# A change to a kernel

A Trainium2 kernel in Tile. Each change is traced through the code before it is run; then its result is given, and at the end why.

## The inputs

From the reference program:

~~~python
kernel_name = 'mk_flamingo_gated_d1_seqx_r4_b3d528'
~~~

The reference program's inputs, by name, type and shape:

~~~text
x: float32 [4, 512, 256]
ctx_1024: float32 [4, 512, 256]
g_xattn: float32 [1]
g_ffn: float32 [1]
L0_xattn_W_kv: float32 [256, 512]
L0_xattn_W_q: float32 [256, 256]
L0_xattn_W_proj: float32 [256, 256]
L0_xattn_b_proj: float32 [256]
L0_ffn_gate_w: float32 [8, 256]
L0_ffn_w_up: float32 [8, 768, 256]
L0_ffn_w_down: float32 [8, 256, 384]
L0_ffn_sg_gate: float32 [384, 256]
L0_ffn_sg_up: float32 [384, 256]
L0_ffn_sg_down: float32 [256, 384]
~~~

## The kernel

This version passes the check below.

~~~python
from contextlib import ExitStack
from itertools import islice
import concourse.bass as bass
import concourse.tile as tile
from concourse import mybir
from concourse.masks import make_identity
from concourse._compat import with_exitstack
F32 = mybir.dt.float32
FR = mybir.dt.float32r
BF = mybir.dt.bfloat16
I32 = mybir.dt.int32
U32 = mybir.dt.uint32
AF = mybir.ActivationFunctionType
ALU = mybir.AluOpType
AX = mybir.AxisListType
ENG = mybir.EngineType
PSUM = bass.MemoryType.PSUM
DRAM = bass.MemoryType.DRAM
P = 128
B, S, D = 4, 512, 256
H, HD = 16, 16
NT = S // P
GH = 4
NG = H // GH
E, F = 8, 384
N = B * S
RG = N + P
ROWS = E * RG + P
NSLOT = (2 * N) // P + E - 1
HT = S // 2
NB = {"mx": 3, "st": 2, "av": 1, "ms": 2}
LEAD = 24
STG = 5
RC = (0,)
RH = (0,)
TAIL = [2, 0, 2, 2, 2, 2, 1, 0, 0, 0, 0, 0, 1, 1, 1, 1, 1, 1, 0, 1, 1]
TURN = 3
LNB = 4
WARM = 60
D_POW, D_XN, D_LO, D_RK, D_MT, D_AVS, D_FIN, D_SIDE, D_LT, RATE = 2, 1, 3, 4, 2, 3, 5, 6, 2, 1.4
FEW = (2 * N) // P + E // 2
@with_exitstack
def kernel_body(
    ctx: ExitStack,
    tc: tile.TileContext,
    x: bass.AP,
    memT: bass.AP,
    g_x: bass.AP,
    g_f: bass.AP,
    wkv: bass.AP,
    wq: bass.AP,
    wp: bass.AP,
    bp: bass.AP,
    gateT: bass.AP,
    upT: bass.AP,
    dnT: bass.AP,
    sguT: bass.AP,
    sdT: bass.AP,
    out: bass.AP,
):
    nc = tc.nc
    class InOrder:
        def __init__(self, eng):
            self.eng = eng
        def __getattr__(self, name):
            f = getattr(self.eng, name)
            def call(*a, **k):
                i = f(*a, **k)
                tc.keep_in_program_order(i)
                return i
            return call
    tensor, scalar, vector = InOrder(nc.tensor), nc.scalar, nc.vector
    acts, vecs, gps = InOrder(nc.scalar), InOrder(nc.vector), InOrder(nc.gpsimd)
    const = ctx.enter_context(tc.tile_pool(name="const", bufs=1))
    dram = ctx.enter_context(tc.tile_pool(name="dram", bufs=1, space=DRAM))
    psum = ctx.enter_context(tc.tile_pool(name="psum", bufs=2, space=PSUM))
    def bank(tag, name):
        return psum.tile([P, 512], F32, tag=tag, name=name, bufs=NB[tag])
    def split(hi, lo, src, spare=None):
        if spare is not None:
            scalar.copy(spare, src)
        scalar.copy(hi, src)
        if spare is not None:
            nc.gpsimd.tensor_tensor(lo, spare, hi.bitcast(F32), ALU.subtract)
        else:
            vector.tensor_tensor(lo, src, hi.bitcast(F32), ALU.subtract)
    def part(hi, lo, src, eng, act=None):
        (act or scalar).copy(hi, src)
        eng.tensor_tensor(lo, src, hi.bitcast(F32), ALU.subtract)
    def mm3(ps, lh, ll, rh, rl, n, pause=0):
        k = 0
        for c in range(n):
            for a, r in ((lh, rh), (lh, rl), (ll, rh)):
                tensor.matmul(ps, a(c), r(c), start=(k == 0), stop=(k == 3 * n - 1))
                k += 1
                if pause and k % pause == 0 and k < 3 * n:
                    yield True
    def run(*gens):
        for g in gens:
            for _ in g:
                pass
    def chain(*gens):
        for g in gens:
            yield from g
    def idle(n):
        for _ in range(n):
            yield
    shx = ctx.enter_context(ExitStack())
    shp = shx.enter_context(tc.tile_pool(name="shp", bufs=1, side="right"))
    late = ExitStack()
    lp1 = late.enter_context(tc.tile_pool(name="lp1", bufs=1, side="right"))
    att = ExitStack()
    aw = att.enter_context(tc.tile_pool(name="aw", bufs=1))
    ap2 = att.enter_context(tc.tile_pool(name="ap2", bufs=2))
    ident = const.tile([P, P], F32, name="ident")
    make_identity(nc, ident)
    mhalf = const.tile([P, 1], F32, name="mhalf")
    nc.gpsimd.memset(mhalf, -0.5)
    WU = 2 * 2 * F
    WD = 3 * D
    sh = shp.tile([P, WU + WD], FR, name="sh")
    sl = shp.tile([P, WU + WD], FR, name="sl")
    wh = aw.tile([P, 2, 3 * D], FR, name="wh")
    wl = aw.tile([P, 2, 3 * D], FR, name="wl")
    ph = lp1.tile([P, 2, D], FR, name="ph")
    pl = lp1.tile([P, 2, D], FR, name="pl")
    gh = lp1.tile([P, 2, E], FR, name="gh")
    gl = lp1.tile([P, 2, E], FR, name="gl")
    tg = const.tile([P, 2], F32, name="tg")
    tgx = tg[:, 0:1]
    tgf = tg[:, 1:2]
    tgb = lp1.tile([P, D], F32, name="tgb")
    meta = const.tile([1, 2 * NSLOT + 1], I32, name="meta")
    rows_d = dram.tile([ROWS, 2], F32, name="rows_d")
    xn_d = dram.tile([RG, D], F32, name="xn_d")
    xt_d = [dram.tile([P, 2, 2, S], F32, name=f"xt_d{b}") for b in range(B)]
    x1_d = [dram.tile([P, NT, D], F32, name=f"x1_d{b}") for b in range(B)]
    state, early = {}, {}
    xin, cin, xtt, attns, dds = {}, {}, {}, {}, {}
    scatters = []
    wait = mybir.DependencyInfo(mybir.DependencyClass.Sync, mybir.DependencyReason.DATA)
    def load_x(b):
        xt = lp1.tile([P, NT, D], F32, tag="xt", name=f"xt_{b}", bufs=3)
        for i in range(2):
            InOrder(nc.sync).dma_start(
                out=xt[:, 2 * i : 2 * i + 2, :], in_=x[b, i * HT : (i + 1) * HT].rearrange("(t p) d -> p t d", p=P)
            )
        xin[b] = xt
    def load_c(b):
        ch = aw.tile([P, 2, S], FR, tag="ch", name=f"ch_{b}")
        cl = aw.tile([P, 2, S], FR, tag="cl", name=f"cl_{b}")
        ct = aw.tile([P, 2, S], F32, tag="ct", name=f"ct_{b}")
        InOrder(nc.sync).dma_start(out=ct, in_=memT[b].rearrange("(c p) n -> p c n", p=P))
        cin[b] = ch, cl, ct
    def load_w(src, nm, eng=None):
        w = src.shape[1]
        st = ap2.tile([P, 2, D], F32, tag="spare", name=f"w_{nm}", bufs=3)
        InOrder(eng or nc.sync).dma_start(out=st[:, :, :w], in_=src.rearrange("(c p) f -> p c f", p=P))
        return st[:, :, :w]
    def moments(xs, nm):
        st = lp1.tile([P, NT, 6], F32, tag="ln_st", name=f"lnst_{nm}", bufs=2)
        mv = lp1.tile([P, NT, 2], F32, tag="ln_mv", name=f"lnmv_{nm}", bufs=LNB)
        for t in range(NT):
            vecs.bn_stats(st[:, t, :], xs(t))
            if t:
                vecs.bn_aggr(mv[:, t - 1, :], st[:, t - 1, :])
            yield
        vecs.bn_aggr(mv[:, NT - 1, :], st[:, NT - 1, :])
        y = lp1.tile([P, NT], F32, tag="ln_y", name=f"lny_{nm}", bufs=LNB)
        gps.tensor_scalar(y, mv[:, :, 1], 1e-5, None, ALU.add)
        gps.tensor_tensor(y, y, mhalf.to_broadcast([P, NT]), ALU.pow)
        h = lp1.tile([P, NT], F32, tag="ln_h", name=f"lnh_{nm}", bufs=LNB)
        gps.tensor_tensor(h, mv[:, :, 0], y, ALU.mult)
        gps.tensor_scalar(h, h, -1.0, None, ALU.mult)
        early[nm] = h, y
    def layernorm(xs, outs, nm, vec, pool):
        st = lp1.tile([P, NT, 6], F32, tag="ln_st", name=f"lnst_{nm}", bufs=2)
        mv = lp1.tile([P, NT, 2], F32, tag="ln_mv", name=f"lnmv_{nm}", bufs=LNB)
        for t in range(NT):
            vec.bn_stats(st[:, t, :], xs(t))
            vec.bn_aggr(mv[:, t, :], st[:, t, :])
        y = lp1.tile([P, NT], F32, tag="ln_y", name=f"lny_{nm}", bufs=LNB)
        pool.tensor_scalar(y, mv[:, :, 1], 1e-5, None, ALU.add)
        pool.tensor_tensor(y, y, mhalf.to_broadcast([P, NT]), ALU.pow)
        yield
        for t in range(NT):
            vec.tensor_scalar(outs(t), xs(t), mv[:, t, 0:1], y[:, t : t + 1], ALU.subtract, ALU.mult)
    def spare(nm, on):
        return ap2.tile([P, S], F32, tag="spare", name=f"spare_{nm}", bufs=3) if on else None
    def halves_of(hi, lo, src, nm, relief):
        if relief:
            sp = spare(nm, True)
            acts.copy(sp, src)
            acts.copy(hi, src)
            nc.gpsimd.tensor_tensor(lo, sp, hi.bitcast(F32), ALU.subtract)
            yield
        else:
            acts.copy(hi, src)
            yield True
            vecs.tensor_tensor(lo, src, hi.bitcast(F32), ALU.subtract)
    def transposed(src, hi, lo, nm, paced=True):
        for c in range(2):
            ps = bank("ms", f"tp_{nm}_{c}")
            for t in range(NT):
                tensor.transpose(ps[:, t * P : (t + 1) * P], src(t, c), ident)
            if paced:
                yield from halves_of(hi[:, c, :], lo[:, c, :], ps, f"{nm}_{c}", c in RC)
            else:
                split(hi[:, c, :], lo[:, c, :], ps)
                yield
    vext, qst, kst = [], [], []
    for i in range(2):
        vext.append(aw.tile([P, NT, H, 32], F32, name=f"vext{i}"))
    for i in range(3):
        qst.append(aw.tile([P, 2, 2, S], FR, name=f"qst{i}"))
        kst.append(aw.tile([P, 2, S], FR, name=f"kst{i}"))
    def fill_stacks(i, eng):
        eng.memset(qst[i].bitcast(F32), 0.0)
        eng.memset(kst[i].bitcast(F32), 1.0)
    def fill_vext(i):
        gps.memset(vext[i][:, :, :, HD:32], 0.0)
        gps.memset(vext[i][:, :, :, HD : HD + 1], 1.0)
    def prep_c(b):
        ch, cl, ct = cin[b]
        for c in range(2):
            part(ch[:, c], cl[:, c], ct[:, c], nc.gpsimd, acts)
            yield
    def shift(b):
        gps.tensor_tensor(xin[b], xin[b], tgb.unsqueeze(1).to_broadcast([P, NT, D]), ALU.add)
    def norm(xs, outs, nm):
        if nm not in early:
            yield from moments(xs, nm)
            yield D_POW
        h, y = early[nm]
        for t in range(NT):
            acts.activation(outs(t), xs(t), AF.Identity, bias=h[:, t : t + 1], scale=y[:, t : t + 1])
            yield
        yield D_XN
    def prep_x(b):
        xt = xin[b]
        xn = aw.tile([P, NT, D], F32, tag="xn", name=f"xn_{b}")
        yield from norm(lambda t: xt[:, t, :], lambda t: xn[:, t, :], f"a{b}")
        nc.gpsimd.tensor_tensor(xt, xt, tgb.unsqueeze(1).to_broadcast([P, NT, D]), ALU.add)
        th = aw.tile([P, 2, S], FR, tag="th", name=f"th_{b}")
        tl = aw.tile([P, 2, S], FR, tag="tl", name=f"tl_{b}")
        xtt[b] = th, tl
        yield from transposed(lambda t, c: xn[:, t, c * P : (c + 1) * P], th, tl, f"x{b}")
        yield D_LO
    def values(b):
        ch, cl, _ = cin[b]
        for t in range(NT):
            ps = bank("ms", f"v_{b}_{t}")
            yield from mm3(
                ps[:, 0:D],
                lambda c: ch[:, c, t * P : (t + 1) * P],
                lambda c: cl[:, c, t * P : (t + 1) * P],
                lambda c: wh[:, c, 2 * D : 3 * D],
                lambda c: wl[:, c, 2 * D : 3 * D],
                2,
                3,
            )
            acts.copy(vext[b % 2][:, t, :, 0:HD], ps[:, 0:D].rearrange("p (h d) -> p h d", d=HD))
            yield
    def heads(n, sides=(1, 0), pinned=None, queue=None):
        b, j = n // 2, n % 2
        for side in sides:
            hi, lo = cin[b][:2] if side else xtt[b]
            ps = bank("ms" if n else "st", f"p_{n}_{side}")
            c0 = side * D + j * P
            yield from mm3(
                ps,
                lambda c: wh[:, c, c0 : c0 + P],
                lambda c: wl[:, c, c0 : c0 + P],
                lambda c: hi[:, c, :],
                lambda c: lo[:, c, :],
                2,
                2,
            )
            hl = ap2.tile([P, 2, S], FR, tag="hl", name=f"hl_{n}_{side}")
            if pinned:
                part(hl[:, 0, :], hl[:, 1, :], ps, *pinned)
            else:
                yield from halves_of(hl[:, 0, :], hl[:, 1, :], ps, f"h{n}_{side}", n > 1 and side in RH)
            dd = dram.tile([8, 48, S], F32, name=f"dd_{n}_{side}")
            dds[n, side] = dd
            for k, o in ((0, 0), (1, 0), (2, 1)) if side == 0 else ((0, 0), (2, 0), (1, 1)):
                (queue or nc.sync).dma_start(out=dd[:, k * HD : (k + 1) * HD], in_=hl[:, o, :].bitcast(F32))
            yield
    def stack(gg, sides=(1, 0), queue=None):
        n, o = gg // 2, GH * (gg % 2)
        q = qst[gg % 3].bitcast(F32)
        k = kst[gg % 3].bitcast(F32)
        for side in sides:
            src = dds[n, side][o : o + GH].rearrange("(i t) r n -> t r i n", t=2)
            for t in range(2):
                r = slice(64 * t, 64 * t + 48)
                (queue or nc.sync).dma_start(out=k[r] if side else q[r, :, t, :], in_=src[t])
    def maxima(groups):
        def finish(gg, mx):
            mps = bank("ms", f"mt_{gg}")
            tensor.transpose(mps[0 : GH * NT, 0:P], mx.rearrange("p h t -> p (h t)"), ident)
            mt = ap2.tile([GH * NT, P], FR, tag="mt", name=f"mtn_{gg}")
            acts.activation(mt, mps[0 : GH * NT, 0:P], AF.Copy, scale=-1.0)
            nc.sync.dma_start(out=qst[gg % 3].bitcast(F32)[P - 1 : P], in_=mt.bitcast(F32))
        prev = None
        for gg in groups:
            q, k = qst[gg % 3], kst[gg % 3]
            mx = ap2.tile([P, GH, NT], F32, tag="mx", name=f"mx_{gg}")
            for i in range(GH):
                for t in range(NT):
                    if prev is not None and (i, t) == (0, D_MT):
                        finish(*prev)
                        prev = None
                    ps = bank("mx", f"s_{gg}_{i}_{t}")
                    tensor.matmul(
                        ps,
                        q[0 : P - 1, i // 2, i % 2, t * P : (t + 1) * P],
                        k[0 : P - 1, i // 2, :],
                        start=True,
                        stop=True,
                    )
                    vecs.tensor_reduce(mx[:, i, t : t + 1], ps, AX.X, ALU.max)
                    yield
            prev = (gg, mx)
        for _ in range(D_MT):
            yield
        finish(*prev)
    def exact(gg):
        b, g = gg // NG, gg % NG
        q, k = qst[gg % 3], kst[gg % 3]
        if g == 0:
            attns[b] = lp1.tile([P, NT, D], F32, tag="attn", name=f"attn_{b}")
        av = None
        def avs(kt, et):
            for i in range(GH):
                tensor.matmul(
                    av[32 * i : 32 * i + 32, :],
                    vext[b % 2][:, kt, GH * g + i, :],
                    et[:, i, :],
                    start=(kt == 0),
                    stop=(kt == NT - 1),
                )
        prev = None
        for kt in range(NT):
            et = ap2.tile([P, GH, S], F32, tag="et", name=f"et_{gg}_{kt}")
            for i in range(GH):
                u = NT * kt + i
                if gg > 0 and u == D_AVS:
                    state["avs"]()
                if gg > 0 and u == D_FIN:
                    state["fin"]()
                more = gg == B * NG - 1 or (gg == B * NG - 2 and kt >= 2)
                ps = bank("mx" if more and i % 2 else "st", f"st_{gg}_{kt}_{i}")
                tensor.matmul(
                    ps, k[:, i // 2, kt * P : (kt + 1) * P], q[:, i // 2, i % 2, :], start=True, stop=True
                )
                acts.activation(et[:, i, :], ps, AF.Exp, scale=0.25)
                if i == 1:
                    if kt > 0:
                        if kt == 1:
                            av = bank("av", f"av_{gg}")
                        avs(kt - 1, prev)
                    elif gg > 0:
                        state["av"]()
                yield
            prev = et
        def last_av():
            avs(NT - 1, prev)
        def copy_av():
            av_s = ap2.tile([P, S], F32, tag="avs", name=f"avs_{gg}")
            acts.copy(av_s, av)
            state["av_s"] = av_s
        def fin():
            attn = attns[b]
            av_s = state["av_s"]
            ps = bank("ms", f"avt_{gg}")
            for t in range(NT):
                tensor.transpose(ps[:, t * P : (t + 1) * P], av_s[:, t * P : (t + 1) * P], ident)
            pv = ps.rearrange("p (n d) -> p n d", d=32)
            rc = ap2.tile([P, NT * GH], F32, tag="rc", name=f"rc_{gg}")
            vecs.reciprocal(rc, pv[:, :, HD])
            vecs.tensor_tensor(
                attn[:, :, g * 64 : (g + 1) * 64].rearrange("p t (h d) -> p t h d", d=HD),
                pv[:, :, 0:HD].rearrange("p (t h) d -> p t h d", t=NT),
                rc.rearrange("p (t h) -> p t h", t=NT).unsqueeze(3).to_broadcast([P, NT, GH, HD]),
                ALU.mult,
            )
        state["av"] = last_av
        state["avs"] = copy_av
        state["fin"] = fin
    def post(b):
        relief = b < B - 1
        acts_, vecs_ = (acts, vecs) if relief else (scalar, vector)
        attn = attns[b]
        x1 = xin[b]
        ah = lp1.tile([P, 2, S], FR, tag="ah", name=f"ah_{b}")
        al = lp1.tile([P, 2, S], FR, tag="al", name=f"al_{b}")
        yield from transposed(lambda t, c: attn[:, t, c * P : (c + 1) * P], ah, al, f"o{b}", relief)
        yield D_LO
        for t in range(NT):
            ps = bank("ms", f"o_{b}_{t}")
            yield from mm3(
                ps[:, 0:D],
                lambda c: ah[:, c, t * P : (t + 1) * P],
                lambda c: al[:, c, t * P : (t + 1) * P],
                lambda c: ph[:, c, :],
                lambda c: pl[:, c, :],
                2,
                3,
            )
            vecs_.scalar_tensor_tensor(x1[:, t, :], ps[:, 0:D], tgx, x1[:, t, :], ALU.mult, ALU.add)
            yield
        nc.sync.dma_start(out=x1_d[b], in_=x1)
        rt = lp1.tile([P, NT, D], F32, tag="rt", name=f"rt_{b}")
        if relief:
            yield from norm(lambda t: x1[:, t, :], lambda t: rt[:, t, :], f"f{b}")
        else:
            run(layernorm(lambda t: x1[:, t, :], lambda t: rt[:, t, :], f"f{b}", vector, nc.gpsimd))
        nc.sync.dma_start(out=xn_d[b * S : (b + 1) * S, :].rearrange("(t p) d -> p t d", p=P), in_=rt)
        ent = lp1.tile([P, NT, 2, 2], F32, tag="ent", name=f"ent_{b}")
        nc.gpsimd.iota(ent.bitcast(I32)[:, :, :, 0], pattern=[[P, NT], [0, 2]], base=b * S, channel_multiplier=1)
        if not relief:
            yield
        xh = lp1.tile([P, 2, 2, S], FR, tag="xh", name=f"xh_{b}")
        yield from transposed(lambda t, c: rt[:, t, c * P : (c + 1) * P], xh[:, 0], xh[:, 1], f"f{b}", relief)
        nc.sync.dma_start(out=xt_d[b], in_=xh.bitcast(F32))
        yield D_LO
        ps = bank("ms", f"lg_{b}")
        yield from mm3(
            ps[0:E, :],
            lambda c: gh[:, c, :],
            lambda c: gl[:, c, :],
            lambda c: xh[:, 0, c, :],
            lambda c: xh[:, 1, c, :],
            2,
            2,
        )
        ls = lp1.tile([E, S], F32, tag="ls", name=f"ls_{b}")
        acts_.copy(ls, ps[0:E, :])
        yield D_LT
        lt = bank("ms", f"lt_{b}")
        for t in range(NT):
            tensor.transpose(lt[:, t * E : (t + 1) * E], ls[:, t * P : (t + 1) * P], ident[0:E, 0:E])
        lg = lp1.tile([P, NT, E], F32, tag="lg", name=f"lgs_{b}")
        vecs_.tensor_copy(lg.rearrange("p t e -> p (t e)"), lt[:, 0 : NT * E])
        v8 = lp1.tile([P, NT, 8], F32, tag="v8", name=f"v8_{b}")
        i8 = lp1.tile([P, NT, 8], U32, tag="i8", name=f"i8_{b}")
        for t in range(NT):
            vecs_.max(v8[:, t, :], lg[:, t, :])
            vecs_.max_index(i8[:, t, :], v8[:, t, :], lg[:, t, :])
            if t == 1:
                yield
        yield
        ix = lp1.tile([P, NT, 2], F32, tag="ix", name=f"ix_{b}")
        vecs_.tensor_copy(ix, i8[:, :, 0:2])
        oh = lp1.tile([P, NT, 2, E], F32, tag="oh", name=f"oh_{b}")
        for c in range(2):
            vecs_.tensor_tensor(
                oh[:, :, c, :],
                iota8.unsqueeze(1).to_broadcast([P, NT, E]),
                ix[:, :, c].unsqueeze(2).to_broadcast([P, NT, E]),
                ALU.is_equal,
            )
        yield
        mb = lp1.tile([P, NT, E], BF, tag="mb", name=f"mb_{b}")
        vecs_.tensor_tensor(mb, oh[:, :, 0, :], oh[:, :, 1, :], ALU.add)
        for t in range(NT):
            i = b * NT + t
            vecs_.tensor_tensor(macc[:, i + 1, :], macc[:, i, :], mb[:, t, :], ALU.add)
        sm = lp1.tile([P, 3, NT], F32, tag="sm", name=f"sm_{b}")
        vecs_.tensor_tensor(sm[:, 0, :], v8[:, :, 1], v8[:, :, 0], ALU.subtract)
        acts_.activation(sm[:, 1, :], sm[:, 0, :], AF.Exp)
        yield D_RK
        rp = bank("ms", f"rk_{b}")
        tensor.matmul(rp[:, 0 : NT * E], tri, mb.rearrange("p t e -> p (t e)"), start=True, stop=False)
        tensor.matmul(
            rp[:, 0 : NT * E],
            ones_bf,
            macc[:, b * NT : (b + 1) * NT, :].rearrange("p t e -> p (t e)"),
            start=False,
            stop=True,
        )
        vecs_.tensor_scalar(sm[:, 2, :], sm[:, 1, :], 1.0, None, ALU.add)
        vecs_.reciprocal(sm[:, 0, :], sm[:, 2, :])
        vecs_.tensor_scalar(ent[:, :, 0, 1], sm[:, 0, :], tgf, None, ALU.mult)
        vecs_.tensor_tensor(ent[:, :, 1, 1], ent[:, :, 0, 1], sm[:, 1, :], ALU.mult)
        rk = lp1.tile([P, NT, E], F32, tag="rk", name=f"rks_{b}")
        vecs_.tensor_tensor(
            rk,
            rp[:, 0 : NT * E].rearrange("p (t e) -> p t e", e=E),
            ebase.unsqueeze(1).to_broadcast([P, NT, E]),
            ALU.add,
        )
        vecs_.tensor_tensor(oh, oh, rk.unsqueeze(2).to_broadcast([P, NT, 2, E]), ALU.mult)
        df = lp1.tile([P, NT, 2], F32, tag="df", name=f"df_{b}")
        vecs_.tensor_reduce(df, oh, AX.X, ALU.add)
        di = lp1.tile([P, NT, 2], I32, tag="di", name=f"di_{b}")
        vecs_.tensor_copy(di, df)
        for t in range(NT):
            for c in range(2):
                i = nc.gpsimd.indirect_dma_start(
                    out=rows_d,
                    out_offset=bass.IndirectOffsetOnAxis(ap=di[:, t, c : c + 1].bitcast(U32), axis=0),
                    in_=ent[:, t, c, :],
                    in_offset=None,
                    bounds_check=ROWS - 1,
                    oob_is_err=True,
                )
                tc.add_manual_dep(i.ins, state["pad"].ins.name, wait, reason="rows are filled once the pads lie there")
                tc.declare_no_dep(i.ins, group="rows", reason="no two scatters write the same row")
                tc.add_to_no_dep_group("rows", i.ins)
                scatters.append(i)
    def slot_table():
        cp = bank("ms", "cnt")
        tensor.matmul(cp[:, 0:E], ones_bf, macc[:, B * NT, :], start=True, stop=True)
        ci = lp1.tile([1, E], I32, name="ci")
        vector.tensor_scalar(ci, cp[0:1, 0:E], float(P - 1), None, ALU.add)
        cj = lp1.tile([1, E], I32, name="cj")
        vector.tensor_scalar(cj, ci, 7, None, ALU.logical_shift_right)
        nt = lp1.tile([1, E], F32, name="nt")
        vector.tensor_copy(nt, cj)
        cum = lp1.tile([1, E], F32, name="cum")
        vector.tensor_copy(cum, nt)
        for e in range(1, E):
            vector.tensor_tensor(cum[:, e : e + 1], cum[:, e - 1 : e], nt[:, e : e + 1], ALU.add)
        done = lp1.tile([1, NSLOT, E], F32, name="done")
        vector.tensor_tensor(done, cum.unsqueeze(1).to_broadcast([1, NSLOT, E]), slots, ALU.is_le)
        es = lp1.tile([1, NSLOT], F32, name="es")
        vector.tensor_reduce(es, done, AX.X, ALU.add)
        vector.tensor_tensor(done, done, nt.unsqueeze(1).to_broadcast([1, NSLOT, E]), ALU.mult)
        sb = lp1.tile([1, NSLOT], F32, name="sb")
        vector.tensor_reduce(sb, done, AX.X, ALU.add)
        vector.tensor_tensor(sb, slots[:, :, 0], sb, ALU.subtract)
        vector.tensor_scalar(sb, sb, float(P), None, ALU.mult)
        vector.scalar_tensor_tensor(sb, es, float(RG), sb, ALU.mult, ALU.add)
        vector.tensor_scalar(meta[:, 0:NSLOT], sb, float(E * RG), None, ALU.min)
        vector.tensor_copy(meta[:, 2 * NSLOT : 2 * NSLOT + 1], cum[:, E - 1 : E])
        vector.tensor_scalar(meta[:, NSLOT : 2 * NSLOT], es, float(E - 1), None, ALU.min)
        yield
    wk, wv, wq_ = slice(D, 2 * D), slice(2 * D, 3 * D), slice(0, D)
    ones_bf = const.tile([P, P], BF, name="ones_bf")
    vecs.memset(ones_bf, 1.0)
    ps = bank("ms", "warm")
    for _ in range(WARM):
        tensor.matmul(ps[:, 0:P], ones_bf, ones_bf, start=True, stop=True)
    load_x(0)
    stk = load_w(wkv[:, 0:D], "k")
    load_c(0)
    stq = load_w(wq, "q")
    load_x(1)
    stv = load_w(wkv[:, D : 2 * D], "v")
    load_x(2)
    sync = InOrder(nc.sync)
    sync.dma_start(out=tg[:, 0:1], in_=g_x.rearrange("(o c) -> o c", o=1).to_broadcast([P, 1]))
    sync.dma_start(out=tg[:, 1:2], in_=g_f.rearrange("(o c) -> o c", o=1).to_broadcast([P, 1]))
    sync.dma_start(out=tgb, in_=bp.rearrange("(o c) -> o c", o=1).to_broadcast([P, D]))
    fill_stacks(0, gps)
    xt = xin[0]
    xn = aw.tile([P, NT, D], F32, tag="xn", name="xn_0")
    ln = layernorm(lambda t: xt[:, t, :], lambda t: xn[:, t, :], "a0", vecs, gps)
    next(ln)
    part(wh[:, :, wk], wl[:, :, wk], stk, vecs, acts)
    run(ln)
    ch, cl, ct = cin[0]
    for c in range(2):
        part(ch[:, c], cl[:, c], ct[:, c], gps, acts)
    part(wh[:, :, wq_], wl[:, :, wq_], stq, vecs, acts)
    th = aw.tile([P, 2, S], FR, tag="th", name="th_0")
    tl = aw.tile([P, 2, S], FR, tag="tl", name="tl_0")
    xtt[0] = th, tl
    for c in range(2):
        ps = bank("ms", f"tp_x0_{c}")
        for t in range(NT):
            tensor.transpose(ps[:, t * P : (t + 1) * P], xn[:, t, c * P : (c + 1) * P], ident)
        part(th[:, c], tl[:, c], ps, vecs, acts)
    run(heads(0, (1,), (vecs, acts), sync), heads(0, (0,), (vecs, acts), sync))
    stack(0, (1, 0), sync)
    fill_stacks(1, gps)
    acts.activation(tg, tg, AF.Tanh)
    part(wh[:, :, wv], wl[:, :, wv], stv, vecs, acts)
    vecs.tensor_scalar(tgb, tgb, tgx, None, ALU.mult)
    run(moments(lambda t: xin[1][:, t, :], "a1"))
    fill_vext(0)
    stack(1, (1, 0), sync)
    fill_stacks(2, gps)
    shift(0)
    fill_vext(1)
    run(moments(lambda t: xin[2][:, t, :], "a2"))
    tri = const.tile([P, P], BF, name="tri")
    gps.affine_select(
        tri, ones_bf, pattern=[[1, P]], compare_op=ALU.is_gt, fill=0.0, base=0, channel_multiplier=-1
    )
    iota8 = lp1.tile([P, E], F32, name="iota8")
    gps.iota(iota8, pattern=[[1, E]], base=0, channel_multiplier=0, allow_small_or_imprecise_dtypes=True)
    ebase = lp1.tile([P, E], F32, name="ebase")
    gps.iota(ebase, pattern=[[RG, E]], base=0, channel_multiplier=0, allow_small_or_imprecise_dtypes=True)
    slots = lp1.tile([1, NSLOT, E], F32, name="slots")
    gps.iota(
        slots, pattern=[[1, NSLOT], [0, E]], base=0, channel_multiplier=0, allow_small_or_imprecise_dtypes=True
    )
    macc = lp1.tile([P, B * NT + 1, E], BF, name="macc")
    gps.memset(macc[:, 0, :], 0.0)
    def rest_of_start():
        stp, stg = load_w(wp, "p"), load_w(gateT, "g")
        yield 3
        part(ph, pl, stp, nc.gpsimd, acts)
        yield
        part(gh, gl, stg, nc.gpsimd, acts)
        yield
        nblk = ROWS // P
        zero = ap2.tile([P, D], F32, tag="avs", name="zero")
        nc.gpsimd.memset(zero, 0.0)
        nc.gpsimd.dma_start(out=out[N : N + P, :], in_=zero)
        nc.gpsimd.dma_start(out=xn_d[N : N + P, :], in_=zero)
        pad = ap2.tile([P, nblk, 2], I32, tag="avs", name="pad")
        nc.gpsimd.memset(pad, 0)
        nc.gpsimd.iota(pad[:, :, 0], pattern=[[1, nblk]], base=0, channel_multiplier=nblk)
        yield 2
        vecs.tensor_scalar(pad[:, :, 0], pad[:, :, 0], P - 1, None, ALU.bitwise_and)
        vecs.tensor_scalar(pad[:, :, 0], pad[:, :, 0], N, None, ALU.bitwise_or)
        state["pad"] = nc.gpsimd.dma_start(out=rows_d.rearrange("(p a) c -> p a c", p=P), in_=pad.bitcast(F32))
        yield 2
    def shared_weights():
        pieces = [(sguT, c * P, k * F, F) for c in range(2) for k in range(2)]
        pieces += [(sdT, f * P, 0, D) for f in range(3)]
        o = 0
        prev = None
        for src, r, c, w in pieces + [(None, 0, 0, 0)]:
            if src is not None:
                st = ap2.tile([P, F], F32, tag="sst", name=f"sst_{o}")
                nc.sync.dma_start(out=st[:, :w], in_=src[r : r + P, c : c + w])
            if prev:
                po, pw, ps = prev
                part(sh[:, po : po + pw], sl[:, po : po + pw], ps[:, :pw], nc.gpsimd, acts)
            if src is not None:
                prev = o, w, st
            o += w
            yield 3
    class Turns:
        def __init__(self):
            self.now, self.open, self.chains, self.credit = 0, None, [], 0
        def add(self, *gens, first=False):
            c = [chain(*gens), self.now]
            self.chains.insert(0 if first else len(self.chains), c)
            return c
        def turn(self):
            self.now += 1
            self.credit = min(self.credit + RATE, 2)
            due = [c for c in self.chains if c[1] <= self.now]
            if self.open:
                due = [self.open]
            while due and self.credit >= 1:
                self.take(due.pop(0))
                self.credit -= 1
                if self.open:
                    break
        def take(self, c):
            r = next(c[0], "end")
            self.open = c if r is True else None
            if r == "end":
                self.chains.remove(c)
            else:
                c[1] = self.now + 1 + (0 if r is True else r or 0)
        def finish(self, c):
            while c in self.chains:
                self.take(self.open or c)
    turns = Turns()
    first = turns.add(values(0), heads(1))
    m = maxima(range(B * NG))
    for k in range(LEAD):
        next(m)
        turns.turn()
    turns.finish(first)
    load_c(1)
    stack(2)
    posts = [post(b) for b in range(B)]
    sides = {0: chain(rest_of_start(), shared_weights()), 1: posts[0], 2: posts[1], 3: posts[2]}
    for gg in range(B * NG):
        b, g = gg // NG, gg % NG
        if g == 0:
            if b + 1 < B:
                pc = turns.add(prep_c(b + 1), first=True)
                px = turns.add(prep_x(b + 1), heads(2 * b + 2), values(b + 1), heads(2 * b + 3), first=True)
            n_side = 0
        for k, _ in enumerate(exact(gg)):
            next(m, None)
            turns.turn()
            if g == 0 and k == D_SIDE:
                if gg:
                    turns.finish(side)
                side = turns.add(sides[b])
        if g == 2 and b + 1 < B:
            assert dds.get((2 * b + 2, 0)) is not None, "heads are late"
        if g == 3:
            if b + 1 < B:
                turns.finish(pc)
                turns.finish(px)
            if b + 1 == B:
                turns.finish(side)
            if b + 2 < B:
                load_c(b + 2)
                if b:
                    load_x(b + 2)
        if gg + 3 < B * NG:
            stack(gg + 3)
    class Item:
        pass
    def half_item(b, h):
        it = Item()
        it.nm = f"{b}{h}"
        it.ps = {}
        tok = slice(h * HT, (h + 1) * HT)
        def load_():
            it.xs = shp.tile([P, 2, 2, HT], FR, tag="xs", name=f"xs_{it.nm}", bufs=2)
            nc.sync.dma_start(out=it.xs.bitcast(F32), in_=xt_d[b][:, :, :, tok])
            it.x1 = shp.tile([P, 2, D], F32, tag="x1s", name=f"x1s_{it.nm}", bufs=2)
            nc.sync.dma_start(out=it.x1, in_=x1_d[b][:, 2 * h : 2 * h + 2, :])
        def up_(f):
            ps = bank("mx", f"gu_{it.nm}_{f}")
            for k in range(2):
                def w(t, c):
                    o = (2 * c + k) * F + f * P
                    return t[:, o : o + P]
                run(mm3(
                    ps[:, k * HT : (k + 1) * HT],
                    lambda c: w(sh, c),
                    lambda c: w(sl, c),
                    lambda c: it.xs[:, 0, c, :],
                    lambda c: it.xs[:, 1, c, :],
                    2,
                ))
            it.ps[f] = ps
        def gate_(f):
            ps = it.ps.pop(f)
            if f == 0:
                it.fh = fp.tile([P, 3, HT], FR, tag="fh", name=f"fh_{it.nm}")
                it.fl = fp.tile([P, 3, HT], FR, tag="fl", name=f"fl_{it.nm}")
            sg = fp.tile([P, HT], F32, tag="sg", name=f"sg_{it.nm}_{f}")
            scalar.activation(sg, ps[:, 0:HT], AF.Silu)
            hh = fp.tile([P, HT], F32, tag="hh", name=f"hh_{it.nm}_{f}")
            vector.tensor_tensor(hh, sg, ps[:, HT : 2 * HT], ALU.mult)
            scalar.copy(it.fh[:, f, :], hh)
            vector.tensor_tensor(it.fl[:, f, :], hh, it.fh[:, f, :].bitcast(F32), ALU.subtract)
        def down_(t):
            yp = bank("st", f"ys_{it.nm}_{t}")
            run(mm3(
                yp[:, 0:D],
                lambda f: it.fh[:, f, t * P : (t + 1) * P],
                lambda f: it.fl[:, f, t * P : (t + 1) * P],
                lambda f: sh[:, WU + f * D : WU + (f + 1) * D],
                lambda f: sl[:, WU + f * D : WU + (f + 1) * D],
                3,
            ))
            vector.scalar_tensor_tensor(it.x1[:, t, :], yp[:, 0:D], tgf, it.x1[:, t, :], ALU.mult, ALU.add)
            if t == 1:
                o = b * S + h * HT
                nc.sync.dma_start(out=out[o : o + HT, :].rearrange("(t p) d -> p t d", p=P), in_=it.x1)
        it.load, it.up, it.gate, it.down = load_, up_, gate_, down_
        return it
    def routed_item(s):
        it = Item()
        it.nm = f"r{s}"
        def load_():
            r0 = nc.values_load(meta[0:1, s : s + 1], engines=[ENG.SP], min_val=0, max_val=ROWS - P, skip_runtime_bounds_check_because="slot_table() keeps it in range")
            it.ent = fp.tile([P, 2], F32, tag="ent", name=f"ent_{it.nm}", bufs=6)
            i = nc.sync.dma_start(out=it.ent, in_=rows_d[bass.ds(r0, P), :])
            for j in scatters:
                tc.add_manual_dep(i.ins, j.ins.name, wait, reason="the list is complete")
            it.xg = fp.tile([P, D], F32, tag="xg", name=f"xg_{it.nm}", bufs=3)
            nc.gpsimd.indirect_dma_start(
                out=it.xg,
                out_offset=None,
                in_=xn_d,
                in_offset=bass.IndirectOffsetOnAxis(ap=it.ent[:, 0:1].bitcast(U32), axis=0),
                bounds_check=RG - 1,
                oob_is_err=True,
            )
        def expert():
            it.e = nc.values_load(
                meta[0:1, NSLOT + s : NSLOT + s + 1],
                engines=[ENG.PE],
                min_val=0,
                max_val=E - 1,
                skip_runtime_bounds_check_because="slot_table() keeps it in range",
            )
        def turn():
            tp = bank("ms", f"xt_{it.nm}")
            for c in range(2):
                tensor.transpose(tp[:, c * P : (c + 1) * P], it.xg[:, c * P : (c + 1) * P], ident)
            it.gx = shp.tile([P, 2, D], FR, tag="xs", name=f"gx_{it.nm}", bufs=2)
            split(it.gx[:, 0, :], it.gx[:, 1, :], tp[:, 0:D])
        def dyn(w, o, n):
            return w[:, bass.ds(it.e, 1), o : o + n].rearrange("p a f -> p (a f)")
        it.load = load_
        it.expert = expert
        it.turn = turn
        it.xh = lambda c: it.gx[:, 0, c * P : (c + 1) * P]
        it.xl = lambda c: it.gx[:, 1, c * P : (c + 1) * P]
        it.uh = lambda c, k: dyn(uh, (2 * c + k) * F, F)
        it.ul = lambda c, k: dyn(ul, (2 * c + k) * F, F)
        it.dw = lambda f, n: dw[:, bass.ds(it.e, 1), f, 0:n, :].rearrange("p a n d -> p (a n d)")
        def store(yp):
            yy = shp.tile([P, 2, D], F32, tag="x1s", name=f"yy_{it.nm}", bufs=2)
            y0, ys = yy[:, 0, :], yy[:, 1, :]
            scalar.activation(y0, yp[:, D : 2 * D], AF.Copy, scale=it.ent[:, 1:2])
            vector.scalar_tensor_tensor(ys, yp[:, 0:D], it.ent[:, 1:2], y0, ALU.mult, ALU.add)
            nc.gpsimd.indirect_dma_start(
                out=out,
                out_offset=bass.IndirectOffsetOnAxis(ap=it.ent[:, 0:1].bitcast(U32), axis=0),
                in_=ys,
                in_offset=None,
                bounds_check=RG - 1,
                oob_is_err=True,
                compute_op=ALU.add,
            )
        it.store = store
        return it
    def up(it):
        gp = bank("mx", f"g_{it.nm}")
        upp = bank("st", f"u_{it.nm}")
        for ps, k in ((gp, 0), (upp, 1)):
            run(mm3(ps[:, 0:F], it.xh, it.xl, lambda c: it.uh(c, k), lambda c: it.ul(c, k), 2))
        it.gu = gp, upp
    def gate(it):
        gp, upp = it.gu
        sg = fp.tile([P, F], F32, tag="sg", name=f"sg_{it.nm}")
        scalar.activation(sg, gp[:, 0:F], AF.Silu)
        it.hh = fp.tile([P, F], F32, tag="hh", name=f"hh_{it.nm}")
        vector.tensor_tensor(it.hh, sg, upp[:, 0:F], ALU.mult)
    def turn_h(it):
        tp = bank("ms", f"h_{it.nm}")
        for f in range(3):
            tensor.transpose(tp[:, f * P : (f + 1) * P], it.hh[:, f * P : (f + 1) * P], ident)
        it.fh = fp.tile([P, F], FR, tag="fh", name=f"fh_{it.nm}")
        it.fl = fp.tile([P, F], FR, tag="fl", name=f"fl_{it.nm}")
        split(it.fh, it.fl, tp[:, 0:F])
    def down(it):
        yp = bank("av", f"y_{it.nm}")
        for f in range(3):
            fs = slice(f * P, (f + 1) * P)
            tensor.matmul(yp, it.fh[:, fs], it.dw(f, 2), start=(f == 0), stop=(f == 2))
            if f < 2:
                tensor.matmul(yp[:, 0:D], it.fl[:, fs], it.dw(f, 1), start=False, stop=False)
                if f == 1:
                    fs = slice(2 * P, 3 * P)
                    tensor.matmul(yp[:, 0:D], it.fl[:, fs], it.dw(2, 1), start=False, stop=False)
        it.store(yp)
    halves = [half_item(b, h) for b in range(B) for h in range(2)]
    items = [routed_item(s) for s in range(NSLOT)]
    halves[0].load()
    halves[1].load()
    halves[0].up(0)
    state["av"]()
    halves[0].up(1)
    state["avs"]()
    state["fin"]()
    att.close()
    ew = ctx.enter_context(tc.tile_pool(name="ew", bufs=1, reuse_waits="tile"))
    fp = ctx.enter_context(tc.tile_pool(name="fp", bufs=2, reuse_waits="tile"))
    uh = ew.tile([P, E, WU], FR, name="uh")
    ul = ew.tile([P, E, WU], FR, name="ul")
    def pieces(kind):
        for e in range(E):
            for o in range(0, WU, F) if kind == "up" else range(3):
                st = fp.tile([P, F], F32, tag="stg", name=f"st_{kind}{e}_{o}", bufs=STG)
                state["turn"] = (state.get("turn", 0) + 1) % TURN
                eng = nc.gpsimd if state["turn"] == 0 else vector
                if kind == "up":
                    c, k = o // (2 * F), o % (2 * F)
                    nc.sync.dma_start(out=st, in_=upT[c * P : (c + 1) * P, e, k : k + F])
                    part(uh[:, e, o : o + F], ul[:, e, o : o + F], st, eng)
                else:
                    nc.sync.dma_start(out=st[:, :D], in_=dnT[e, o * P : (o + 1) * P, :])
                    part(dw[:, e, o, 0, :], dw[:, e, o, 1, :], st[:, :D], eng)
                yield
    halves[0].gate(0)
    halves[0].gate(1)
    tail = chain(posts[B - 1], slot_table())
    conv = pieces("up")
    done = set()
    def routed(what, j):
        if 0 <= j < len(items) and (what, j) not in done:
            done.add((what, j))
            f = {"up": up, "gate": gate, "turn_h": turn_h, "down": down}.get(what)
            if f is None:
                getattr(items[j], what)()
            else:
                f(items[j])
    units = []
    for i in range(len(halves) + 1):
        if i < len(halves):
            units += [(i, "up", f) for f in range(3)]
        if i:
            units += [(i - 1, "down", t) for t in range(2)]
    for step, (i, what, j) in enumerate(units[2:]):
        it = halves[i]
        if what == "up":
            it.up(j)
            it.gate(j)
            if j == 0 and i >= 1 and i + 1 < len(halves):
                halves[i + 1].load()
        else:
            it.down(j)
        for _ in range(TAIL[step] if step < len(TAIL) else 0):
            with tc.high_priority():
                next(tail, None)
        if step == len(TAIL):
            run(tail)
            late.close()
            dwp = ctx.enter_context(tc.tile_pool(name="dwp", bufs=1, reuse_waits="tile", side="right"))
            dw = dwp.tile([P, E, 3, 2, D], FR, name="dw")
            conv = chain(conv, pieces("down"))
            with tc.high_priority():
                for k in range(3):
                    routed("load", k)
        if (i, what, j) == (len(halves) - 1, "up", 2):
            routed("expert", 0)
            routed("turn", 0)
        for _ in islice(conv, 2):
            pass
    run(conv)
    def slots_of(lo, hi):
        for i in range(lo - 3, hi):
            for what, k in (
                ("turn_h", 0),
                ("load", 3),
                ("turn", 2),
                ("up", 1),
                ("gate", 1),
                ("expert", 2),
                ("down", 0),
            ):
                if i + k < hi:
                    routed(what, i + k)
    slots_of(0, FEW)
    rows = nc.values_load(meta[0:1, 2 * NSLOT : 2 * NSLOT + 1], min_val=0, max_val=NSLOT, skip_runtime_bounds_check_because="slot_table() keeps it in range")
    with tc.If(rows > FEW):
        slots_of(FEW, NSLOT)
def layout(inputs):
    import numpy as np
    n = {k: np.asarray(v) for k, v in inputs.items()}
    return {
        "x": n["x"],
        "memT": n["ctx_1024"].transpose(0, 2, 1),
        "g_x": n["g_xattn"],
        "g_f": n["g_ffn"],
        "wkv": n["L0_xattn_W_kv"],
        "wq": n["L0_xattn_W_q"],
        "wp": n["L0_xattn_W_proj"],
        "bp": n["L0_xattn_b_proj"],
        "gateT": n["L0_ffn_gate_w"].T,
        "upT": n["L0_ffn_w_up"].transpose(2, 0, 1),
        "dnT": n["L0_ffn_w_down"].transpose(0, 2, 1),
        "sguT": np.concatenate([n["L0_ffn_sg_gate"], n["L0_ffn_sg_up"]], axis=0).T,
        "sdT": n["L0_ffn_sg_down"].T,
    }
def kernel(**inputs):
    import numpy as np
    import concourse.bacc as bacc
    from concourse.bass_utils import run_bass_kernel_spmd
    nc = bacc.Bacc("TRN2", target_bir_lowering=False, num_devices=1)
    arrays, args = {}, []
    for name, a in layout(inputs).items():
        a = np.ascontiguousarray(a)
        arrays[f"in_{name}_dram"] = a
        args.append(nc.dram_tensor(f"in_{name}_dram", a.shape, mybir.dt.from_np(a.dtype), kind="ExternalInput").ap())
    args.append(nc.dram_tensor("out_0_dram", (RG, D), F32, kind="ExternalOutput").ap())
    with tile.TileContext(nc) as tc:
        kernel_body(tc, *args)
    r = run_bass_kernel_spmd(nc, [arrays], core_ids=[0])
    return r.results[0]["out_0_dram"][:N].reshape(B, S, D)
~~~

## The check

Each version is built for the chip and then run in the instruction-level simulator with its race detector on. The run must end, and the outputs must be finite and agree with the reference within bounds. A version can fail by a data race, a semaphore race, a deadlock, NaN or inf, wrong values, a read of memory that it has not written, or a refusal by the build. The simulator fills memory that was never written with NaN and refuses most reads of bytes that still belong to an earlier tile. Tile gives a tile its slot at its first write; tiles of one tag take their slots in the order in which the code first writes them, while other ready work may be reordered; a deadlock over slots is found when the kernel is built.

## Change 1, to the kernel above

~~~diff
--- before.py
+++ after.py
@@ -674,21 +674,20 @@
     load_c(1)
     stack(2)
     posts = [post(b) for b in range(B)]
-    sides = {0: chain(rest_of_start(), shared_weights()), 1: posts[0], 2: posts[1], 3: posts[2]}
+    def until(u):
+        while turns.now < u:
+            yield u - turns.now - 1
+    later = [g for b in range(B - 1) for g in (until(LEAD + NG * NT * NT * (b + 1) + D_SIDE), posts[b])]
+    side = turns.add(rest_of_start(), shared_weights(), *later)
     for gg in range(B * NG):
         b, g = gg // NG, gg % NG
         if g == 0:
             if b + 1 < B:
                 pc = turns.add(prep_c(b + 1), first=True)
                 px = turns.add(prep_x(b + 1), heads(2 * b + 2), values(b + 1), heads(2 * b + 3), first=True)
-            n_side = 0
         for k, _ in enumerate(exact(gg)):
             next(m, None)
             turns.turn()
-            if g == 0 and k == D_SIDE:
-                if gg:
-                    turns.finish(side)
-                side = turns.add(sides[b])
         if g == 2 and b + 1 < B:
             assert dds.get((2 * b + 2, 0)) is not None, "heads are late"
         if g == 3:
~~~

### Trace

1. The diff, in order.
   - The dict `sides` goes. `until(u)` comes: a generator yielding delays until `turns.now >= u`.
   - `later` interleaves `until(24 + 64(b+1) + 6)` with `posts[0..2]`, so u = 94, 158, 222.
   - One chain `side` is added at now = 24, before the first `px`/`pc`.
   - Unused `n_side` goes, as do the adds at k == D_SIDE and the `turns.finish(side)` there. The finish at b+1 == B stays.
   - No shape or pool changes. Trace order moves for tags "spare", "avs", "sst", "attn", "xt", "ms".

2. `until`: at now < u it yields u-now-1, and `take` sets c[1] = now+1+(u-now-1) = u. An integer 1 fails `r is True`, so nothing opens. By the final finish now = 280 > 222, so it cannot spin. Closed.

3. Can a post start before its `attn` is complete? `fin` of gg=3 is called in gg=4 at u=5, before turn 94; `post(0)` cannot start before turn 94. The same holds at 158 and 222. Closed.

4. The reverse risk: "attn" has one slot. Is a post late enough that the next `attns[b]` is written in code before the old one is transposed? Later PE transposes would then gate an in-order `vecs` write: a cycle, if they depend on anything behind that write. First writes lie before turns 110 (attn_1), 174 (attn_2) and 238 (attn_3). The turns must be walked.

5. First batch. `first` needs 17 takes, so credit is 2 at 24. List order is px, pc, side.
   - px takes 25-29, 31, 32 (open), 33, then D_LO to 37. pc bodies are 25 and 28, end 30, before `heads(2)`.
   - side: 31 (loads), 35, 36. Then px opens at once each turn, except the last take of each `heads` side 0, which is a plain yield.
   - side gets 44 (zero and pad) and 60 (pad DMA). px ends at 61.
   - `shared_weights`: 63, 67, 71, 75, 79, 83, 87; the eighth is due at 91.

6. Second batch. px(2) and pc(2) take 89-94, so the eighth piece runs at 95, due again at 99.
   - At 99 the chain passes `until(94)` and traces the c=0 transposes of attn_0; at 100 c=1, opening side; 101 closes. Both reads precede 110.
   - px heads run 102-109; side 109, 110; px 111-126; side 126, 127; px ends 128.
   - Output projection ends at 131, moments 132-136, normalization 139-142, `xh` 145-147, logits 151-153.
   - `load_x(3)` after turn 152 reuses xt_0, whose last use is traced at 142. Closed.

7. Third batch. px(3) also computes moments: 154-158, 161-165, 167-169, D_LO to 173. pc bodies are 154 and 157, before its heads.
   - side takes 160, 161, 164, 166 (D_RK to 171). At 171 `post(0)` ends, `until(158)` is already met, and attn_1 c=0 is transposed; c=1 at 172. The limit is 174. Closed, by one turn.
   - side closes at 173; px heads 174-181. dds[6,0] exists at 181; `stack(12)` follows turn 184. The `heads are late` assert passes too.

8. Fourth batch. side 181, 182; px 183-198; side 198, 199; px ends 200.
   - Projection ends 203, moments 204-208, normalization 211-215, `xh` 217-219, logits 223-225, top-2 228-230, `yield D_RK` at 231, due 236.
   - From gg=12 no px competes. At 236 `post(1)` ends and attn_2 c=0 is transposed; c=1 at 237. `fin` of gg=12 writes attn_3 before turn 238. Closed, again by one turn.
   - `post(2)` reaches its last wait near 282, and the kept finish drains it before the halves' loads and before `late.close()`.

9. "avs", two slots. Code order: av_s of gg=0 (before 44), zero and pad (44), its `fin` (before 46), av_s of gg=1 (before 60), pad's `vecs` work and DMA (60), av_s of gg=2 (before 76). While pad is live, the other slot is freed by the zero DMAs or by `fin`, neither needing later in-order work. av_s of gg=2 follows all uses of pad. No cycle.

10. "spare", three slots: spare_x1_0 and then stp, stg at 31 follow w_k, w_q, w_v, all consumed already. stp and stg are used by 36, the next spare is near 43. Closed. "sst" tiles are consumed one piece later, as before.

11. "ms", two slots: can an open matmul group, `mt` and `avt` pile up? `mt` falls at turns 3 mod 16 and `avt` before 14 mod 16; an open run lasts at most four turns. Each is read in its own call. Closed.

12. `state["pad"]` is set at 60, before any scatter; all posts' scatters are appended before `routed("load", k)`. DRAM reads of `xt_d[0]`, `x1_d[0]` follow their writes in code. The posts stay sequential, so their one-slot tags keep order.

13. Nothing found fails. The riskiest access is `post(2)`'s transpose of attn_2 at turn 237, closed by `state["fin"]()` at `u == D_FIN` in gg=13, one turn later. The forecast is a pass, with thin margins resting on the hand count.

Verdict before the run: it passes the check (chance of passing: 83 in 100).

### Result

The version deadlocked.

~~~text
DeadlockException: Deadlock detected!
Tile ent_2_3342 (needed by I-3343, InstIota from kernel.py::421) is waiting for a slot of tag 'ent' of pool 'lp1' (bufs=1); all of that tag's slots are held by ent_1_2812.
Tile x1s_10_3653 (needed by I-3654, InstDMACopy from kernel.py::716) is waiting for a slot of tag 'x1s' of pool 'shp' (bufs=2); all of that tag's slots are held by x1s_00_3517, x1s_01_3521.
Tile xs_10_3651 (needed by I-3652, InstDMACopy from kernel.py::714) is waiting for a slot of tag 'xs' of pool 'shp' (bufs=2); all of that tag's slots are held by xs_00_3515, xs_01_3519.
Tile attn_3_2787 (needed by I-3031, InstTensorTensor from kernel.py::68) is waiting for a slot of tag 'attn' of pool 'lp1' (bufs=1); all of that tag's slots are held by attn_2_1955.
Tile tp_o2_0_3083 (needed by I-3084, InstMatmult from kernel.py::68) is waiting for a slot of tag 'ms' of pool 'psum' (bufs=2); all of that tag's slots are held by avt_12_3024, rk_1_3043.
If the tiles on a line above must be live at the same time, raise bufs= for their tag or give some of them another tag.
  line 967, in kernel: with tile.TileContext(nc) as tc:
~~~

## Trying a fix

`attn_3` waits for the only "attn" slot, held by `attn_2`. Its write in `fin` of gg=12 (I-3031) precedes `rk_1` and `tp_o2_0` (I-3084) in code. `tp_o2_0` needs an "ms" slot, but `rk_1`'s readers follow that write on in-order `vecs`, as do `avt_12`'s last reader and the write itself: a cycle. The remaining lines follow from it. Step 8 miscounted. At turns 128 and 201 px's final `take` leaves credit 0.8, so the side waits another turn. `D_RK` falls at 233, due 238; `fin` runs before turn 238. Replacing the adds and finish at `D_SIDE` with one chain removed the guarantee. One repair is to trace every `attn` read before the next `fin` with g == 0. A second slot costs 4096 bytes of nearly full SBUF; draining to a mark does not.

~~~diff
--- before.py
+++ after.py
@@ -397,4 +397,5 @@
         al = lp1.tile([P, 2, S], FR, tag="al", name=f"al_{b}")
         yield from transposed(lambda t, c: attn[:, t, c * P : (c + 1) * P], ah, al, f"o{b}", relief)
+        state["read"] = b
         yield D_LO
         for t in range(NT):
@@ -689,4 +690,7 @@
             next(m, None)
             turns.turn()
+            if g == 1 and k == D_FIN - 1:
+                while state.get("read", -1) < b - 1:
+                    turns.take(turns.open or side)
         if g == 2 and b + 1 < B:
             assert dds.get((2 * b + 2, 0)) is not None, "heads are late"
~~~

At gg=5, 9 and 13 the loop advances the side until both transposes of the old `attn` and their "ms" reads are traced, just before `fin` runs. Open groups close first, and `until` is already met, so the loop ends. The single chain stays and no space is added. At gg=9 it closes one take early, moving later turns by about one. The remaining risk is another slot cycle or race in `post(2)` or the tail, hidden until now. Chance of passing: 84 in 100.

The patched version passed the check.

The pass confirms that reading the old `attn` before the next `fin` removes the cycle; it was not run on a chip. The patch cures the fault and gives up the free pacing of up to two takes. Draining after g == 0's loop should also serve, but that was not run. At gg=5 the loop takes nothing, since `tp_o0` closed at turn 101. "as do `avt_12`'s last reader and the write itself" is false: that reader is the write.

## Why change 1 failed

A tile in a one-slot tag cannot be written until the old tile's last read, and that read must not depend on anything behind the write in an in-order stream. This comes from the pool's `bufs=1`, `InOrder` and the message. Before the change, `turns.finish(side)` at `k == D_SIDE` ended the earlier post and `turns.add(sides[b])` added the next one early in the batch, well before the write.

On a chip. The build stops while the instructions are being ordered, so no program exists and nothing reaches a chip.

The trace in hindsight. Step 4 named the right cycle; the walk that closed it miscounted. Turn 126 spends the credit to 0 and turn 127 leaves 0.4, so turn 128 starts at 1.8 and cannot pay for px's "end" and a side take. Step 6's "Output projection ends at 131" should read 132.

Step 7 then moves by one turn as well, but its conclusion holds: `attn_1` is transposed at 172 and 173, still before 174. In step 8 the slip comes again, and the projection ends at 205, not 203.

Steps 8 and 13 rested on a one-turn margin with the credit assumed, not carried. Writing `self.credit` beside each turn would have shown the deadlock. Step 11 also fails: it took each bank's read in its own call as enough, but a read that is blocked in order leaves both "ms" slots full.

To carry over. When a change drops a forced drain such as `turns.finish(side)` and leaves a one-slot tile to a credit-based pacer, carry the credit through every turn, counting the take that ends a chain, before accepting a margin of one turn between the last read and an in-order next write.
